# Removal of the partial-phase debugging path and of the separate launch helper; program construction moved into the entry function

A Trainium2 kernel in raw Bass, reviewed for correctness before it was run.

## The reference

~~~python
import numpy as np
import jax
import jax.numpy as jnp
def _softmax(x, axis=-1):
    return jax.nn.softmax(x, axis=axis)
def _gelu(x):
    return jax.nn.gelu(x, approximate=True)
def _silu(x):
    return jax.nn.silu(x)
def _sigmoid(x):
    return jax.nn.sigmoid(x)
def _layernorm(x, axis=-1, eps=1e-05):
    m = jnp.mean(x, axis=axis, keepdims=True)
    v = jnp.var(x, axis=axis, keepdims=True)
    return (x - m) / jnp.sqrt(v + eps)
def _scatter_add(tgt, idx, src, axis=0):
    return tgt.at[idx].add(src)
def _segment_sum(src, seg, n):
    return jax.ops.segment_sum(src, seg, n)
kernel_name = 'mk_seq_preln_d2_jaxref_r8_aef635'
def setup_inputs(seed: int=0):
    np.random.seed(seed)
    _w = jnp.asarray
    def _L0_attn_setup():
        import jax, jax.numpy as jnp
        import numpy as np
        BH = 32
        BW = 32
        key = jax.random.key(seed)
        k1, k2, k3, k4 = jax.random.split(key, 4)
        B, S, K, N = (2, 256, 512, 512)
        data = jax.random.normal(k1, (B, S, K), dtype=jnp.float32)
        weight = jax.random.normal(k2, (N, K), dtype=jnp.float32) * 0.02
        bias = jax.random.normal(k3, (N,), dtype=jnp.float32) * 0.02
        Nb, Kb = (N // BH, K // BW)
        block_on = jax.random.uniform(k4, (Nb, Kb)) < 0.3
        mask = jnp.repeat(jnp.repeat(block_on, BH, axis=0), BW, axis=1).astype(jnp.int32)
        return {'data': data, 'mask': mask, 'weight': weight, 'bias': bias}
    _L0_attn_in = _L0_attn_setup()
    def _L0_ffn_setup():
        import jax, jax.numpy as jnp
        import numpy as np
        K_TOP = 8
        key = jax.random.key(seed)
        k1, k2, k3 = jax.random.split(key, 3)
        B, S, H, E = (4, 512, 512, 64)
        hidden_states = jax.random.normal(k1, (B, S, H), dtype=jnp.float32)
        router_weight = jax.random.normal(k2, (E, H), dtype=jnp.float32)
        router_bias = jnp.zeros((E,), dtype=jnp.float32)
        expert_bias = jax.random.normal(k3, (E, H), dtype=jnp.float32) * 0.1
        return {'hidden_states': hidden_states, 'router_weight': router_weight, 'router_bias': router_bias, 'expert_bias': expert_bias}
    _L0_ffn_in = _L0_ffn_setup()
    def _L1_attn_setup():
        import jax, jax.numpy as jnp
        import numpy as np
        B, S, HID = (1, 256, 512)
        H, HK, D = (32, 8, 128)
        L = D // 4
        key = jax.random.key(seed)
        ks = jax.random.split(key, 7)
        s = 0.02
        return {'hidden_states': jax.random.normal(ks[0], (B, S, HID), jnp.float32), 'Wq': jax.random.normal(ks[1], (H * D, HID), jnp.float32) * s, 'Wk_down': jax.random.normal(ks[2], (HK * L, HID), jnp.float32) * s, 'Wv_down': jax.random.normal(ks[3], (HK * L, HID), jnp.float32) * s, 'Wk_up': jax.random.normal(ks[4], (HK * D, HK * L), jnp.float32) * s, 'Wv_up': jax.random.normal(ks[5], (HK * D, HK * L), jnp.float32) * s, 'Wo': jax.random.normal(ks[6], (HID, H * D), jnp.float32) * s}
    _L1_attn_in = _L1_attn_setup()
    def _L1_ffn_setup():
        import jax, jax.numpy as jnp
        import numpy as np
        HIDDEN = 512
        INTER = 1376
        BATCH, SEQ = (2, 256)
        def _ternary(key, shape):
            return jax.random.randint(key, shape, -1, 2).astype(jnp.float32)
        key = jax.random.key(seed)
        kx, kg, ku, kd = jax.random.split(key, 4)
        x = jax.random.normal(kx, (BATCH, SEQ, HIDDEN), dtype=jnp.float32)
        gate_w = _ternary(kg, (INTER, HIDDEN))
        up_w = _ternary(ku, (INTER, HIDDEN))
        down_w = _ternary(kd, (HIDDEN, INTER))
        gate_scale = jnp.float32(0.02)
        up_scale = jnp.float32(0.02)
        down_scale = jnp.float32(0.02)
        return {'x': x, 'gate_w': gate_w, 'up_w': up_w, 'down_w': down_w, 'gate_scale': gate_scale, 'up_scale': up_scale, 'down_scale': down_scale}
    _L1_ffn_in = _L1_ffn_setup()
    _d = {'L0_attn_data': _L0_attn_in['data'], 'L0_attn_mask': _L0_attn_in['mask'], 'L0_attn_weight': _L0_attn_in['weight'], 'L0_attn_bias': _L0_attn_in['bias'], 'L0_ffn_router_weight': _L0_ffn_in['router_weight'], 'L0_ffn_router_bias': _L0_ffn_in['router_bias'], 'L0_ffn_expert_bias': _L0_ffn_in['expert_bias'], 'L1_attn_Wq': _L1_attn_in['Wq'], 'L1_attn_Wk_down': _L1_attn_in['Wk_down'], 'L1_attn_Wv_down': _L1_attn_in['Wv_down'], 'L1_attn_Wk_up': _L1_attn_in['Wk_up'], 'L1_attn_Wv_up': _L1_attn_in['Wv_up'], 'L1_attn_Wo': _L1_attn_in['Wo'], 'L1_ffn_gate_w': _L1_ffn_in['gate_w'], 'L1_ffn_up_w': _L1_ffn_in['up_w'], 'L1_ffn_down_w': _L1_ffn_in['down_w'], 'L1_ffn_gate_scale': _L1_ffn_in['gate_scale'], 'L1_ffn_up_scale': _L1_ffn_in['up_scale'], 'L1_ffn_down_scale': _L1_ffn_in['down_scale']}
    _x0 = _d['L0_attn_data']
    _d['L0_attn_data'] = jax.random.normal(jax.random.fold_in(jax.random.key(seed), 1), (8, 256, 512), dtype=_x0.dtype)
    del _x0
    return _d
def reference(L0_attn_data, L0_attn_mask, L0_attn_weight, L0_attn_bias, L0_ffn_router_weight, L0_ffn_router_bias, L0_ffn_expert_bias, L1_attn_Wq, L1_attn_Wk_down, L1_attn_Wv_down, L1_attn_Wk_up, L1_attn_Wv_up, L1_attn_Wo, L1_ffn_gate_w, L1_ffn_up_w, L1_ffn_down_w, L1_ffn_gate_scale, L1_ffn_up_scale, L1_ffn_down_scale):
    def _L0_attn_ref(data, mask, weight, bias):
        import jax, jax.numpy as jnp
        import numpy as np
        BH = 32
        BW = 32
        N, K = weight.shape
        Nb, Kb = (N // BH, K // BW)
        bm = mask.reshape(Nb, BH, Kb, BW).sum(axis=(1, 3)) > 0
        wb = weight.reshape(Nb, BH, Kb, BW) * bm[:, None, :, None].astype(weight.dtype)
        w = wb.reshape(N, K)
        out = jnp.einsum('bsk,nk->bsn', data, w) + bias
        return out
    def _L0_ffn_ref(hidden_states, router_weight, router_bias, expert_bias):
        import jax, jax.numpy as jnp
        import numpy as np
        K_TOP = 8
        B, S, H = hidden_states.shape
        E = router_weight.shape[0]
        T = B * S
        flat = hidden_states.reshape(T, H)
        logits = jnp.einsum('th,eh->te', flat, router_weight) + router_bias
        scores = jax.nn.softmax(logits, axis=-1)
        topk_w, topk_idx = jax.lax.top_k(scores, K_TOP)
        w_sum = topk_w.sum(axis=-1, keepdims=True)
        w_dense = jnp.zeros((T, E), dtype=scores.dtype).at[jnp.arange(T)[:, None], topk_idx].add(topk_w)
        bias_mix = jnp.einsum('te,eh->th', w_dense, expert_bias)
        out = flat * w_sum + bias_mix
        return out.reshape(B, S, H)
    def _L1_attn_ref(hidden_states, Wq, Wk_down, Wv_down, Wk_up, Wv_up, Wo):
        import jax, jax.numpy as jnp
        import numpy as np
        B, S, HID = (1, 256, 512)
        H, HK, D = (32, 8, 128)
        L = D // 4
        b, s, _ = hidden_states.shape
        q = (hidden_states @ Wq.T).reshape(b, s, H, D).transpose(0, 2, 1, 3)
        kc = (hidden_states @ Wk_down.T).reshape(b, s, HK, L).transpose(0, 2, 1, 3)
        vc = (hidden_states @ Wv_down.T).reshape(b, s, HK, L).transpose(0, 2, 1, 3)
        lat = jnp.concatenate([kc, vc], axis=-1).reshape(b, s, HK * 2 * L)
        k_cmp, v_cmp = jnp.split(lat, 2, axis=-1)
        k = (k_cmp @ Wk_up.T).reshape(b, s, HK, D).transpose(0, 2, 1, 3)
        v = (v_cmp @ Wv_up.T).reshape(b, s, HK, D).transpose(0, 2, 1, 3)
        n_rep = H // HK
        k = jnp.repeat(k, n_rep, axis=1)
        v = jnp.repeat(v, n_rep, axis=1)
        scale = 1.0 / jnp.sqrt(jnp.asarray(D, hidden_states.dtype))
        scores = jnp.einsum('bhqd,bhkd->bhqk', q, k) * scale
        causal = jnp.tril(jnp.ones((s, s), dtype=bool))
        scores = jnp.where(causal, scores, jnp.asarray(-1000000000.0, scores.dtype))
        attn = jax.nn.softmax(scores, axis=-1)
        out = jnp.einsum('bhqk,bhkd->bhqd', attn, v)
        out = out.transpose(0, 2, 1, 3).reshape(b, s, H * D)
        return out @ Wo.T
    def _L1_ffn_ref(x, gate_w, up_w, down_w, gate_scale, up_scale, down_scale):
        import jax, jax.numpy as jnp
        import numpy as np
        HIDDEN = 512
        INTER = 1376
        BATCH, SEQ = (2, 256)
        def _ternary(key, shape):
            return jax.random.randint(key, shape, -1, 2).astype(jnp.float32)
        gate = jnp.einsum('bsh,ih->bsi', x, gate_w) * gate_scale
        up = jnp.einsum('bsh,ih->bsi', x, up_w) * up_scale
        inter = jax.nn.silu(gate) * up
        out = jnp.einsum('bsi,hi->bsh', inter, down_w) * down_scale
        return out
    x = L0_attn_data
    x = x + _L0_attn_ref(_layernorm(x, axis=-1), L0_attn_mask, L0_attn_weight, L0_attn_bias)
    x = x + _L0_ffn_ref(_layernorm(x, axis=-1), L0_ffn_router_weight, L0_ffn_router_bias, L0_ffn_expert_bias)
    x = x + _L1_attn_ref(_layernorm(x, axis=-1), L1_attn_Wq, L1_attn_Wk_down, L1_attn_Wv_down, L1_attn_Wk_up, L1_attn_Wv_up, L1_attn_Wo)
    x = x + _L1_ffn_ref(_layernorm(x, axis=-1), L1_ffn_gate_w, L1_ffn_up_w, L1_ffn_down_w, L1_ffn_gate_scale, L1_ffn_up_scale, L1_ffn_down_scale)
    return x
_drawn_inputs = setup_inputs
def setup_inputs(seed=0):
    import zlib
    import numpy as np
    out = dict(_drawn_inputs(seed))
    spreads = {'L0_ffn_router_bias': (0.0, 0.8)}
    factors = {'L0_attn_bias': 2.882,
     'L1_attn_Wq': 8.0,
     'L1_attn_Wk_down': 5.614,
     'L1_attn_Wv_down': 5.745,
     'L1_attn_Wk_up': 8.0,
     'L1_attn_Wv_up': 3.996,
     'L1_attn_Wo': 3.992,
     'L1_ffn_gate_w': 19.719,
     'L1_ffn_up_w': 6.836,
     'L1_ffn_down_w': 6.833}
    for name, (base, spread) in spreads.items():
        noise = np.random.default_rng([zlib.crc32(name.encode()), seed]).standard_normal(out[name].shape)
        drawn = base * np.exp(spread * noise) if base else spread * noise
        out[name] = jnp.asarray(drawn.astype(out[name].dtype))
    for name, factor in factors.items():
        out[name] = (out[name] * factor).astype(out[name].dtype)
    return out
~~~

## The kernel before

This version passed the check below.

Parts that the change does not touch are left out, as marked.

~~~python
from contextlib import ExitStack
import concourse.bass as bass
from concourse import mybir
F32 = mybir.dt.float32
F32R = mybir.dt.float32r
I32 = mybir.dt.int32
ALU = mybir.AluOpType
ACT = mybir.ActivationFunctionType
AX_X = mybir.AxisListType.X
P = 128
HID = 512
KC = HID // P
BATCH, SEQ = 8, 256
TOKENS = BATCH * SEQ
TILES = TOKENS // P
EXPERTS = 64
BLOCK = 32
EPS = 1e-5
KV_HEADS = 8
GROUP = 4
HEAD = 128
LATENT = 32
PAIRS = BATCH // 2
PAIR = 2 * SEQ
SCALE = float(HEAD) ** -0.5
MASKED = -1.0e30
INTER = 1376
CHUNKS = -(-INTER // P)
GROUPS = TILES // 4
HI, LO = 0, 1
PASSES = ((HI, HI), (LO, HI), (HI, LO))
def known(t):
    return isinstance(t, int)
def skewed(eng, depth, body):
    first = depth + depth % 2 + 2
    for i in range(first):
        body(i, i % 2, lambda k, i=i: i - k >= 0)
    with eng.Fori(first // 2, TILES // 2) as j:
        for par in range(2):
            body(2 * j + par, par, lambda k: True)
    for i in range(TILES, TILES + depth):
        body(i, i % 2, lambda k, i=i: i - k < TILES)
class LayerNorm:
    def __init__(self, sb, sem, name, half, ready):
        self.bn = sb(f"bn_{name}", [P, 2, 6])
        self.mv = sb(f"mv_{name}", [P, 2, 2])
        self.mean = sb(f"mean_{name}", [P, TILES])
        self.ve = sb(f"ve_{name}", [P, TILES])
        self.rstd = sb(f"rstd_{name}", [P, TILES])
        self.half = half
        self.ready = ready
        self.bn_done = sem(f"bn_done_{name}")
        self.mv_done = sem(f"mv_done_{name}")
        self.ve_done = sem(f"ve_done_{name}")
        self.rstd_done = sem(f"rstd_done_{name}")
    def stats(self, dve, src, t, par):
        dve.bn_stats(self.bn[:, par, :], src).then_inc(self.bn_done, 1)
    def aggregate(self, dve, t, par):
        wait_alone(dve, self.bn_done, t + 1, self.ready)
        dve.bn_aggr(self.mv[:, par, :], self.bn[:, par, :]).then_inc(self.mv_done, 1)
    def variance(self, dve, t, par):
        dve.wait_ge(self.mv_done, t + 1)
        dve.tensor_copy(self.mean[:, bass.ds(t, 1)], self.mv[:, par, 0:1])
        dve.tensor_scalar(self.ve[:, bass.ds(t, 1)], self.mv[:, par, 1:2], EPS, None, ALU.add).then_inc(self.ve_done, 1)
    def power(self, pool, t):
        pool.wait_ge(self.ve_done, t + 1)
        pool.tensor_tensor(self.rstd[:, bass.ds(t, 1)], self.ve[:, bass.ds(t, 1)], self.half, ALU.pow).then_inc(self.rstd_done, 1)
    def apply(self, dve, out, src, t):
        dve.wait_ge(self.ve_done, t + 1)
        dve.wait_ge(self.rstd_done, t + 1)
        return dve.tensor_scalar(out, src, self.mean[:, bass.ds(t, 1)], self.rstd[:, bass.ds(t, 1)], ALU.subtract, ALU.mult)
def wait_alone(eng, done, value, ready):
    if not known(value):
        eng.lower_val(value)
    eng.wait_ge(ready, 1)
    eng.wait_ge(done, value)
def hi_part(act, parts, src):
    return act.activation(parts[HI], src, ACT.Copy)
def lo_part(dve, parts, src):
    return dve.tensor_tensor(parts[LO], src, parts[HI].bitcast(F32), ALU.subtract)
def build(nc, x_in, mask_t, w0_t, bias0, router_t, router_bias, expert_bias, kv_down_t, k_up_t, v_up_t,
          wq_g, wo_g, gate_c, up_c, down_c, scales, out, phases=4):
    whole = ExitStack()
    def sem(name):
        return whole.enter_context(nc.semaphore(name))
    def sb(name, shape, dt=F32, stack=whole):
        return stack.enter_context(nc.sbuf_tensor(name, shape, dt))
    def ps(name, shape, stack):
        return stack.enter_context(nc.psum_tensor(name, shape, F32))
    def split(name, shape, stack=whole):
        return [sb(name + "_hi", shape, F32R, stack), sb(name + "_lo", shape, F32R, stack)]
    k_scr = nc.dram_tensor("k_scratch", [KV_HEADS, 2, P, TOKENS], F32, kind="Internal").ap()
    v_scr = nc.dram_tensor("v_scratch", [KV_HEADS, PAIRS, 2, P, 4, HEAD], F32, kind="Internal").ap()
    with whole:
        x = sb("x", [P, TILES, HID])
        ident = sb("ident", [P, P])
        half = sb("half", [P, 1])
        consts = sem("consts")
        ln = [LayerNorm(sb, sem, f"ln{n}", half[:, 0:1], consts) for n in range(4)]
        block_sparse_linear(nc, sem, sb, ps, split, x, ident, half, consts, ln[0], x_in, mask_t, w0_t, bias0)
        if phases >= 1:
            routed_bias(nc, sem, sb, ps, split, x, ident, ln[1], router_t, router_bias, expert_bias)
        if phases >= 2:
            with ExitStack() as held:
                h3 = split("h3", [P, KC, TOKENS], held)
                normalize_for_attention(nc, sem, sb, ps, x, ident, ln[2], h3)
                keys_and_values(nc, sem, sb, ps, split, ident, h3, kv_down_t, k_up_t, v_up_t, k_scr, v_scr)
                if phases >= 3:
                    attention(nc, sem, sb, ps, split, x, ident, h3, wq_g, wo_g, k_scr, v_scr)
        if phases >= 4:
            feed_forward(nc, sem, sb, ps, split, x, ident, ln[3], gate_c, up_c, down_c, scales, out)
        else:
            s_dbg = sem("s_dbg")
            with nc.Block() as block:
                @block.sync
                def _(sp):
                    for t in range(TILES):
                        sp.dma_start(out[t * P:(t + 1) * P, :], x[:, t, :]).then_inc(s_dbg, 16)
                    sp.wait_ge(s_dbg, 16 * TILES)
def block_sparse_linear(nc, sem, sb, ps, split, x, ident, half, consts, ln, x_in, mask_t, w0_t, bias0):
    with ExitStack() as st:
        mask = sb("mask", [P, KC, HID], I32, st)
        w_raw = sb("w0_raw", [P, KC, HID], F32, st)
        w0 = split("w0", [P, KC, HID], st)
        bias = sb("bias0", [P, HID], F32, st)
        same_block = sb("same_block", [P, P], F32, st)
        row_sums = sb("row_sums", [P, KC * HID // BLOCK], F32, st)
        block_on = sb("block_on", [P, KC * HID // BLOCK], F32, st)
        h = sb("h0", [P, 2, HID], F32, st)
        ht = [split(f"h0t{n}", [P, KC, P], st) for n in range(2)]
        ps_t = ps("a_ps_t", [P, 2, HID], st)
        ps_y = ps("a_ps_y", [P, 2, HID], st)
        ps_b = ps("a_ps_b", [P, HID], st)
        x_loaded = [sem(f"a_x_loaded{n}") for n in range(2)]
        mask_loaded, w_loaded, bias_loaded = sem("a_mask_loaded"), sem("a_w_loaded"), sem("a_bias_loaded")
        block_zeroed = sem("a_block_zeroed")
        zeroed, const_done = sem("a_zeroed"), sem("a_const_done")
        rows_done, blocks_done, on_done, masked = sem("a_rows_done"), sem("a_blocks_done"), sem("a_on_done"), sem("a_masked")
        w_hi_done, w_lo_done = sem("a_w_hi_done"), sem("a_w_lo_done")
        h_done, t_done, hi_done, lo_done = sem("a_h_done"), sem("a_t_done"), sem("a_hi_done"), sem("a_lo_done")
        y_done, xb_done, x_done = sem("a_y_done"), sem("a_xb_done"), sem("a_x_done")
        with nc.Block() as block:
            @block.sync
            def _(sp):
                def load(t, par):
                    if not known(t) or t >= 2:
                        sp.wait_ge(x_loaded[par], 8 * (t - par))
                    sp.dma_start(x[:, bass.ds(t, 1), :], x_in[bass.ds(t * P, P), :].rearrange("(a p) f -> p a f", a=1)).then_inc(x_loaded[par], 16)
                load(0, 0)
                load(1, 1)
                with sp.Fori(1, TILES // 2) as j:
                    load(2 * j, 0)
                    load(2 * j + 1, 1)
            @block.scalar
            def _(act):
                act.dma_start(mask[:, :, :], mask_t.rearrange("(c p) n -> p c n", p=P)).then_inc(mask_loaded, 16)
                act.dma_start(w_raw[:, :, :], w0_t.rearrange("(c p) n -> p c n", p=P)).then_inc(w_loaded, 16)
                act.dma_start(bias[:, :], bias0.partition_broadcast(P)).then_inc(bias_loaded, 16)
                act.wait_ge(masked, 1)
                hi_part(act, [w[:, :, :] for w in w0], w_raw[:, :, :]).then_inc(w_hi_done, 1)
                def body(i, par, live):
                    if live(1):
                        t, pt = i - 1, (par - 1) % 2
                        act.wait_ge(t_done, t + 1)
# ... lines 165 to 169 left out
            def _(pool):
                pool.memset(half[:, :], -0.5).then_inc(zeroed, 1)
                pool.memset(ident[:, :], 0.0).then_inc(zeroed, 1)
                pool.wait_ge(zeroed, 2)
                pool.affine_select(out=ident[:, :], in_=ident[:, :], compare_op=ALU.not_equal, fill=1.0, base=0,
                                   pattern=[[-1, P]], channel_multiplier=1).then_inc(consts, 1)
                pool.wait_ge(consts, 1)
# ... lines 177 to 227 left out
            def _(pe):
# ... lines 229 to 233 left out
                def body(i, par, live):
# ... lines 235 to 244 left out
                    if live(1):
# ... lines 246 to 249 left out
                        for c in range(KC):
                            last = pe.transpose(ps_t[:, pt, c * P:(c + 1) * P], h[:, pt, c * P:(c + 1) * P], ident[:, :])
                        last.then_inc(t_done, 1)
                skewed(pe, 2, body)
def routed_bias(nc, sem, sb, ps, split, x, ident, ln, router_t, router_bias, expert_bias):
    with ExitStack() as st:
        router = sb("router", [P, KC, EXPERTS], F32, st)
        r_bias = sb("r_bias", [P, EXPERTS], F32, st)
# ... lines 258 to 265 left out
        rest = sb("r_rest", [P, 2, EXPERTS], F32, st)
        top_sum = sb("r_top_sum", [P, TILES], F32, st)
        inv_total = sb("r_inv_total", [P, TILES], F32, st)
        chosen = sb("r_chosen", [P, 2, P], F32, st)
        chosen_t = sb("r_chosen_t", [P, 2, P], F32, st)
        hh = sb("h1_again", [P, HID], F32, st)
        mix = sb("r_mix", [P, HID], F32, st)
        ps_t = ps("b_ps_t", [P, 2, HID], st)
        ps_l = ps("b_ps_l", [P, 2, HID], st)
        ps_c = ps("b_ps_c", [P, 2, HID], st)
        ps_m = ps("b_ps_m", [P, 2, HID], st)
        loaded, zeroed = sem("b_loaded"), sem("b_zeroed")
        h_done, t_done, ht_done = sem("b_h_done"), sem("b_t_done"), sem("b_ht_done")
# ... lines 279 to 281 left out
        hh_done, u_done, x_done = sem("b_hh_done"), sem("b_u_done"), sem("b_x_done")
        with nc.Block() as block:
            @block.sync
            def _(sp):
                sp.dma_start(router[:, :, :], router_t.rearrange("(c p) n -> p c n", p=P)).then_inc(loaded, 16)
                sp.dma_start(r_bias[:, :], router_bias.partition_broadcast(P)).then_inc(loaded, 16)
                sp.dma_start(e_bias[0:EXPERTS, :], expert_bias).then_inc(loaded, 16)
            @block.gpsimd
            def _(pool):
# ... lines 291 to 378 left out
            def _(pe):
                pe.wait_ge(loaded, 48)
                pe.wait_ge(zeroed, 2)
                def body(i, par, live):
# ... lines 383 to 397 left out
                    if live(3):
                        t, pt = i - 3, (par - 3) % 2
                        pe.wait_ge(chosen_done, t + 1)
                        if not known(t) or t >= 2:
                            pe.wait_ge(ctc_done, t - 1)
                        pe.transpose(ps_c[:, pt, 0:P], chosen[:, pt, :], ident[:, :]).then_inc(ct_done, 1)
                    if live(1):
                        t, pt = i - 1, (par - 1) % 2
# ... lines 406 to 408 left out
                        for c in range(KC):
                            last = pe.transpose(ps_t[:, pt, c * P:(c + 1) * P], h[:, pt, c * P:(c + 1) * P], ident[:, :])
                        last.then_inc(t_done, 1)
                skewed(pe, 4, body)
def normalize_for_attention(nc, sem, sb, ps, x, ident, ln, h3):
    with ExitStack() as st:
        h = sb("h2", [P, 2, HID], F32, st)
        ps_t = ps("c_ps_t", [P, 2, HID], st)
        h_done, t_done, hi_done, lo_done = sem("c_h_done"), sem("c_t_done"), sem("c_hi_done"), sem("c_lo_done")
        def transposed(pt):
            return ps_t[:, pt, :].rearrange("p (c n) -> p c n", c=KC)
        with nc.Block() as block:
            @block.gpsimd
            def _(pool):
# ... lines 423 to 427 left out
            def _(act):
                def body(i, par, live):
                    if live(1):
                        t, pt = i - 1, (par - 1) % 2
                        act.wait_ge(t_done, t + 1)
                        hi_part(act, [p[:, :, bass.ds(t * P, P)] for p in h3], transposed(pt)).then_inc(hi_done, 1)
                skewed(act, 1, body)
            @block.vector
            def _(dve):
                def body(i, par, live):
                    if live(0):
                        ln.stats(dve, x[:, bass.ds(i, 1), :], i, par)
                    if live(2):
                        t, pt = i - 2, par
                        dve.wait_ge(hi_done, t + 1)
                        lo_part(dve, [p[:, :, bass.ds(t * P, P)] for p in h3], transposed(pt)).then_inc(lo_done, 1)
                    if live(0):
                        ln.aggregate(dve, i, par)
# ... lines 446 to 454 left out
            def _(pe):
                def body(i, par, live):
                    if live(1):
# ... lines 458 to 461 left out
                        for c in range(KC):
                            last = pe.transpose(ps_t[:, pt, c * P:(c + 1) * P], h[:, pt, c * P:(c + 1) * P], ident[:, :])
                        last.then_inc(t_done, 1)
                skewed(pe, 1, body)
def kv_tasks():
    tasks = []
    for quad in range(2):
# ... lines 469 to 472 left out
        tasks += down[0:4] + flip[0:2] + down[4:6] + flip[2:4] + down[6:8] + flip[4:6] + keys[0:2] + flip[6:8] + keys[2:] + values
    return tasks
def keys_and_values(nc, sem, sb, ps, split, ident, h3, kv_down_t, k_up_t, v_up_t, k_scr, v_scr):
    SPAN = 4 * SEQ
    BANKS, STAGES = 8, 4
# ... lines 478 to 484 left out
    stage_count = {n: k for k, n in enumerate(stage_order)}
    with ExitStack() as st:
        down_w = split("down_w", [P, KC, 2 * KV_HEADS * LATENT], st)
        up_w = [split(f"up_w{n}", [P, 2, KV_HEADS * HEAD], st) for n in range(2)]
        raw = sb("kv_raw", [P, 2, HID], F32, st)
        z = sb("kv_z", [P, 2, KV_HEADS, 2, 2 * LATENT], F32, st)
        latent = split("latent", [P, 4, 4, KV_HEADS, BLOCK], st)
        stage = [split(f"kv_stage{n}", [P, HID], st) for n in range(STAGES)]
        bank = ps("kv_banks", [P, BANKS, HID], st)
        raw_loaded = [sem(f"kv_raw_loaded{n}") for n in range(2)]
        w_hi_done, w_lo_done = sem("kv_w_hi_done"), sem("kv_w_lo_done")
        task_done, z_done, hi_done, lo_done = sem("kv_task_done"), sem("kv_z_done"), sem("kv_hi_done"), sem("kv_lo_done")
        stored = [sem(f"kv_stored{n}") for n in range(STAGES)]
        pieces = []
        down_rows = kv_down_t.rearrange("(c p) n -> c p n", p=P)
        for c in range(KC):
            pieces.append((down_rows[c], [w[:, c, :] for w in down_w]))
        for n, up_t in enumerate((k_up_t, v_up_t)):
            up_rows = up_t.rearrange("(c p) n -> c p n", p=P)
            for c in range(2):
# ... lines 505 to 507 left out
        def freed(eng, n):
            before = n - BANKS
            if before >= 0:
                if before in down_count:
                    eng.wait_ge(z_done, down_count[before])
                else:
                    eng.wait_ge(lo_done, lo_count[before])
        def outlet(n):
            kind, quad, a, b = tasks[n]
            src = bank[:, n % BANKS, :]
            if kind == "C":
                return ([p[:, a, :, 4 * b:4 * b + 4, :].rearrange("p b h m -> p h b m") for p in latent],
                        src.rearrange("p (h b m) -> p h b m", h=4, b=4))
            return [p[:, :] for p in stage[stage_count[n] % STAGES]], src
        with nc.Block() as block:
            @block.sync
            def _(sp):
                for n, (src, _) in enumerate(pieces):
# ... lines 526 to 528 left out
                for k, n in enumerate(stage_order):
                    kind, quad, a, b = tasks[n]
                    sp.wait_ge(lo_done, lo_count[n])
                    if k >= STAGES:
                        sp.wait_ge(stored[k % STAGES], 32 * (k // STAGES))
                    for part in (HI, LO):
                        src = stage[k % STAGES][part][:, :].bitcast(F32)
                        if kind == "K":
                            pair = 2 * quad + a
                            sp.dma_start(k_scr[b, part, :, pair * PAIR:(pair + 1) * PAIR], src).then_inc(stored[k % STAGES], 16)
                        else:
                            pair = 2 * quad + a // 4
                            sp.dma_start(v_scr[4 * b:4 * b + 4, pair, part, :, a % 4, :].rearrange("g p d -> p g d"),
                                         src.rearrange("p (g d) -> p g d", g=4)).then_inc(stored[k % STAGES], 16)
                for k in range(STAGES):
                    sp.wait_ge(stored[k], 32 * (len(stage_order) // STAGES))
            @block.scalar
            def _(act):
                for n, (_, parts) in enumerate(pieces):
                    act.wait_ge(raw_loaded[n % 2], 16 * (n // 2 + 1))
                    hi_part(act, parts, raw[:, n % 2, :]).then_inc(w_hi_done, 1)
                for n, (kind, quad, a, b) in enumerate(tasks):
                    act.wait_ge(task_done, n + 1)
                    if kind == "Z":
                        before = [at[("C", q, jp, 1)] for q, jp in [(quad, a // 2 - 2) if a >= 4 else (quad - 1, a // 2 + 2)] if q >= 0]
                        if before:
                            act.wait_ge(task_done, before[0] + 1)
                        act.activation(z[:, a // 2 % 2, :, a % 2, :].rearrange("p h (t l) -> p h t l", t=2),
                                       bank[:, n % BANKS, :].rearrange("p (t h l) -> p h t l", t=2, h=KV_HEADS), ACT.Copy).then_inc(z_done, 1)
                    else:
                        if kind == "C" and quad == 1:
                            act.wait_ge(task_done, at[("K", 0, 1, KV_HEADS - 1) if a < 2 else ("V", 0, 7, 1)] + 1)
                        k = stage_count.get(n, 0)
                        if k >= STAGES:
# ... lines 563 to 575 left out
            def _(pe):
                for n, (kind, quad, a, b) in enumerate(tasks):
                    freed(pe, n)
                    out = bank[:, n % BANKS, :]
                    if kind == "Z":
                        if n == 0:
                            pe.wait_ge(w_lo_done, KC)
                        for c in range(KC):
                            for m, (u, v) in enumerate(PASSES):
                                tokens = h3[u][:, c, quad * SPAN:(quad + 1) * SPAN].rearrange("p (n j) -> p n j", j=8)[:, :, a]
                                last = pe.matmul(out, tokens, down_w[v][:, c, :], start=(c == 0 and m == 0), stop=(c == KC - 1 and m == 2))
                    elif kind == "C":
                        pe.wait_ge(z_done, down_count[at[("Z", quad, 2 * a + 1, 0)]])
                        for h in range(4):
                            last = pe.transpose(out[:, h * P:(h + 1) * P], z[:, a % 2, 4 * b + h, :, :].rearrange("p j l -> p (j l)"), ident[:, :])
                    elif kind == "K":
                        if (a, b) == (0, 0):
                            pe.wait_ge(w_lo_done, KC + 4)
                            pe.wait_ge(lo_done, lo_count[at[("C", quad, 1, 1)]])
                        for c in range(2):
                            for m, (u, v) in enumerate(PASSES):
                                last = pe.matmul(out, up_w[0][u][:, c, b * HEAD:(b + 1) * HEAD],
                                                 latent[v][:, c, 2 * a:2 * a + 2, :, :].rearrange("p b h m -> p (b h m)"),
                                                 start=(c == 0 and m == 0), stop=(c == 1 and m == 2))
                    else:
                        if (a, b) == (0, 0):
                            pe.wait_ge(w_lo_done, KC + 8)
# ... lines 603 to 609 left out
def attention(nc, sem, sb, ps, split, x, ident, h3, wq_g, wo_g, k_scr, v_scr):
    HEADS = 2 * GROUP
    with ExitStack() as st:
# ... lines 613 to 621 left out
        inv_sum = sb("inv_sum", [P, 2, GROUP, 2], F32, st)
        prob_t = split("prob_t", [P, 3, GROUP * P], st)
        o = [split(f"o{n}", [P, 2, GROUP, P], st) for n in range(2)]
        causal = sb("causal", [P, 2 * P], F32, st)
        ps_s = ps("ps_s", [P, 2, HID], st)
        ps_q = ps("ps_q", [P, 2, HID], st)
        ps_t = ps("ps_t", [P, 2, HID], st)
        ps_o = ps("ps_o", [P, 2, HID], st)
        k_loaded, v_loaded, raw_loaded = sem("k_loaded"), sem("v_loaded"), sem("raw_loaded")
        mask_zero, mask_done = sem("mask_zero"), sem("mask_done")
# ... lines 632 to 639 left out
        UNITS = PAIRS * KV_HEADS
        LAST = KV_HEADS - 1
        def groups(eng, group):
            group(0, True, False)
            with eng.Fori(1, LAST) as g:
                group(g, False, False)
            group(LAST, False, True)
        with nc.Block() as block:
            @block.sync
            def _(sp):
                def load_raw(src, sets):
# ... lines 651 to 653 left out
                def group(g, first, last):
                    for p in range(PAIRS):
# ... lines 656 to 658 left out
                        for part in (HI, LO):
                            sp.dma_start(k[part][:, :].bitcast(F32), k_scr[bass.ds(g, 1), part, :, p * PAIR:(p + 1) * PAIR].rearrange("a p n -> p (a n)")).then_inc(k_loaded, 16)
                        if not (first and p == 0):
                            sp.wait_ge(pv_done, 4 * u)
                        for part in (HI, LO):
                            sp.dma_start(v[part][:, :, :].bitcast(F32), v_scr[bass.ds(g, 1), p, part, :, :, :].rearrange("a p t d -> p (a t) d")).then_inc(v_loaded, 16)
                        if p == 0:
                            load_raw(wo_g[bass.ds(g, 1), :, :, :].rearrange("a p h n -> p (a h) n"), 2 * g + 1)
                        if p == 1 and not last:
                            load_raw(wq_g[bass.ds(g + 1, 1), :, :, :].rearrange("a p c n -> p (a c) n"), 2 * g + 2)
                load_raw(wq_g[0, :, :, :], 0)
                groups(sp, group)
            @block.gpsimd
# ... lines 672 to 824 left out
            def _(pe):
                def project_query(h, pair):
                    for c in range(KC):
                        for n, (a, b) in enumerate(PASSES):
                            last = pe.matmul(ps_q[:, h % 2, :], wq[a][:, c, h * HEAD:(h + 1) * HEAD], h3[b][:, c, pair * PAIR:(pair + 1) * PAIR],
                                             start=(c == 0 and n == 0), stop=(c == KC - 1 and n == 2))
                    last.then_inc(q_done, 1)
                def group(g, first, last):
                    for p in range(PAIRS):
# ... lines 834 to 847 left out
                        def query(h):
                            if not more:
                                return
                            if h == 0 and p == PAIRS - 1:
                                pe.wait_ge(w_lo, 4 * (2 * g + 2) + 4)
                            if h < 2:
                                if not start:
                                    pe.wait_ge(y_read, 4 * u - 1 + h)
                            else:
                                pe.wait_ge(q_read, GROUP * (u + 1) + h - 1)
                            project_query(h, (p + 1) % PAIRS)
                        def flip(b, blk):
# ... lines 860 to 864 left out
                            for h in range(GROUP):
                                done = pe.transpose(ps_t[:, (b + blk) % 2, h * P:(h + 1) * P], prob[:, b, h, blk * P:(blk + 1) * P], ident[:, :])
                            done.then_inc(t_done, 1)
                        def values(b):
# ... lines 869 to 879 left out
                        def output(b, half):
                            if b == 0 and half == 0 and p == 0:
                                pe.wait_ge(w_lo, 4 * (2 * g + 1) + 4)
                            if b == 0:
                                if more:
                                    pe.wait_ge(q_read, GROUP * (u + 1) + 3 + half)
                                else:
                                    pe.wait_ge(y_read, 4 * u - 1 + half)
                            else:
                                pe.wait_ge(y_read, 4 * u + 1 + half)
                            pe.wait_ge(o_lo, 4 * u + 2 * b + half + 1)
# ... lines 891 to 919 left out
def feed_forward(nc, sem, sb, ps, split, x, ident, ln, gate_c, up_c, down_c, scales, out):
    with ExitStack() as st:
        gate = split("gate", [P, CHUNKS, KC, P], st)
        up = split("up", [P, CHUNKS, KC, P], st)
        down = split("down", [P, CHUNKS, HID], st)
        raw = [sb(f"f_raw{n}", [P, HID], F32, st) for n in range(3)]
        h = sb("h3n", [P, 4, HID], F32, st)
        ht = split("h3t", [P, KC, 4 * P], st)
        act_buf = sb("f_act", [P, 4 * P], F32, st)
        inner = [split(f"inner{n}", [P, 4 * P], st) for n in range(2)]
        scale = sb("f_scale", [P, 3], F32, st)
        ps_r = ps("f_ps_r", [P, 4, HID], st)
        ps_y = ps("f_ps_y", [P, 4, HID], st)
        raw_loaded = [sem(f"f_raw_loaded{n}") for n in range(3)]
        scale_loaded = sem("f_scale_loaded")
# ... lines 935 to 939 left out
        LAST = GROUPS - 1
        weights = (gate, up, down)
        FLIP = 2 * CHUNKS
        def groups(eng, group):
            group(0, True, False)
            with eng.Fori(1, LAST) as g:
                group(g, False, False)
            group(LAST, False, True)
        def piece(w, c):
            if w is down:
                return [part[:, c, :] for part in w]
            return [part[:, c, :, :].rearrange("p c n -> p (c n)") for part in w]
        with nc.Block() as block:
            @block.sync
            def _(sp):
                sp.dma_start(scale[:, :], scales.partition_broadcast(P)).then_inc(scale_loaded, 16)
                for c in range(CHUNKS):
                    for n, src in enumerate((gate_c, up_c, down_c)):
                        if c:
                            sp.wait_ge(w_lo, 3 * (c - 1) + n + 1)
# ... lines 960 to 965 left out
                groups(sp, group)
                sp.wait_ge(stored, 16 * TILES)
            @block.gpsimd
            def _(pool):
# ... lines 970 to 974 left out
            def _(act):
                def flipped(g):
                    for tt in range(4):
                        act.wait_ge(t_done, 4 * g + tt + 1)
                        ring = tt if known(g) and g == 0 else (FLIP + tt) % 4
                        hi_part(act, [w[:, :, tt * P:(tt + 1) * P] for w in ht], ps_r[:, ring, :].rearrange("p (c n) -> p c n", c=KC)).then_inc(h_hi, 1)
                def weight_hi(c):
# ... lines 982 to 1006 left out
            def _(dve):
# ... lines 1008 to 1017 left out
                def flipped(g):
                    for tt in range(4):
                        dve.wait_ge(h_hi, 4 * g + tt + 1)
                        ring = tt if known(g) and g == 0 else (FLIP + tt) % 4
                        lo_part(dve, [w[:, :, tt * P:(tt + 1) * P] for w in ht], ps_r[:, ring, :].rearrange("p (c n) -> p c n", c=KC)).then_inc(h_lo, 1)
                def weight_lo(c):
# ... lines 1024 to 1053 left out
            def _(pe):
                def flip(g):
                    for tt in range(4):
                        pe.wait_ge(h_done, 4 * g + tt + 1)
                        ring = tt if known(g) and g == 0 else (FLIP + tt) % 4
                        if not known(g) or g >= 1:
                            pe.wait_ge((silu_done, prod_done)[tt % 2], CHUNKS * g - (1 if tt < 2 else 0))
                        for c in range(KC):
                            last = pe.transpose(ps_r[:, ring, c * P:(c + 1) * P], h[:, tt, c * P:(c + 1) * P], ident[:, :])
                        last.then_inc(t_done, 1)
                def project(w, c, bank, done):
                    for k in range(KC):
                        for n, (a, b) in enumerate(PASSES):
                            last = pe.matmul(ps_r[:, bank, :], w[a][:, c, k, :], ht[b][:, k, :], start=(k == 0 and n == 0), stop=(k == KC - 1 and n == 2))
                    last.then_inc(done, 1)
                def multiply_down(g, c, first):
                    pe.wait_ge(inner_lo, CHUNKS * g + c + 1)
                    if first:
                        pe.wait_ge(w_lo, 3 * c + 3)
                    for tt in range(4):
                        if c == 0 and not first:
                            pe.wait_ge(x_done, 4 * (g - 1) + tt + 1)
                        for n, (a, b) in enumerate(PASSES):
                            last = pe.matmul(ps_y[:, tt, :], inner[c % 2][a][:, tt * P:(tt + 1) * P], down[b][:, c, :],
                                             start=(c == 0 and n == 0), stop=(c == CHUNKS - 1 and n == 2))
                        if c == CHUNKS - 1:
                            last.then_inc(y_done, 1)
                    if c < CHUNKS - 1:
                        last.then_inc(down_used, 1)
                def group(g, first, last):
                    for c in range(CHUNKS):
                        if c == 0:
                            pe.wait_ge(h_lo, 4 * g + 4)
                        for n, (w, read, done) in enumerate(((gate, silu_done, gate_done), (up, prod_done, up_done))):
                            if first:
                                pe.wait_ge(w_lo, 3 * c + n + 1)
                            if c >= 2:
                                pe.wait_ge(read, CHUNKS * g + c - 1)
                            project(w, c, (2 * c + n) % 4, done)
                        if c >= 1:
                            multiply_down(g, c - 1, first)
                    if not last:
                        flip(g + 1)
                    multiply_down(g, CHUNKS - 1, first)
                flip(0)
                groups(pe, group)
_DTYPES = {"float32": F32, "int32": I32}
def launch(arrays, phases=4):
    import concourse.bacc as bacc
    nc = bacc.Bacc("TRN2", target_bir_lowering=False, num_devices=1)
    args = [nc.dram_tensor(name, a.shape, _DTYPES[str(a.dtype)], kind="ExternalInput").ap() for name, a in arrays.items()]
    out = nc.dram_tensor("out", (TOKENS, HID), F32, kind="ExternalOutput").ap()
    build(nc, *args, out, phases=phases)
    return nc
def lay_out(inputs):
    import numpy as np
    def a(name):
        return np.asarray(inputs[name])
    def rows(w, n):
        return np.ascontiguousarray(w.T.reshape(-1, P, n, w.shape[0] // n).transpose(2, 1, 0, 3))
    def padded(w):
        return np.concatenate([w, np.zeros((CHUNKS * P - INTER, w.shape[1]), w.dtype)], axis=0)
    arrays = {
        "in_x": a("L0_attn_data").reshape(TOKENS, HID),
        "in_mask_t": a("L0_attn_mask").T,
        "in_w0_t": a("L0_attn_weight").T,
        "in_bias0": a("L0_attn_bias"),
        "in_router_t": a("L0_ffn_router_weight").T,
        "in_router_bias": a("L0_ffn_router_bias"),
        "in_expert_bias": a("L0_ffn_expert_bias"),
        "in_kv_down_t": np.concatenate([a("L1_attn_Wk_down").T, a("L1_attn_Wv_down").T], axis=1),
        "in_k_up_t": a("L1_attn_Wk_up").T,
        "in_v_up_t": a("L1_attn_Wv_up").T,
        "in_wq_g": rows(a("L1_attn_Wq"), KV_HEADS),
        "in_wo_g": a("L1_attn_Wo").T.reshape(KV_HEADS, GROUP, HEAD, HID).transpose(0, 2, 1, 3),
        "in_gate_c": rows(padded(a("L1_ffn_gate_w")), CHUNKS).reshape(CHUNKS, P, HID),
        "in_up_c": rows(padded(a("L1_ffn_up_w")), CHUNKS).reshape(CHUNKS, P, HID),
        "in_down_c": padded(a("L1_ffn_down_w").T).reshape(CHUNKS, P, HID),
        "in_scales": np.stack([a("L1_ffn_gate_scale"), a("L1_ffn_up_scale"), a("L1_ffn_down_scale")]),
    }
    return {name: np.ascontiguousarray(v) for name, v in arrays.items()}
def kernel(**inputs):
    from concourse.bass_utils import run_bass_kernel_spmd
    arrays = lay_out(inputs)
    nc = launch(arrays)
    result = run_bass_kernel_spmd(nc, [arrays], core_ids=[0])
    return result.results[0]["out"].reshape(BATCH, SEQ, HID)
~~~

## The change

The change drops the `phases` argument that let the program stop after an early layer and dump `x`. The four layers are now always built in order. The `launch` helper and its `_DTYPES` table are folded into `kernel`, and the DRAM input dtypes come from the numpy arrays through `mybir.dt.from_np`. The instructions sent to the engines are meant to stay the same.

~~~diff
--- before.py
+++ after.py
@@ -78,9 +78,9 @@
     return act.activation(parts[HI], src, ACT.Copy)
 def lo_part(dve, parts, src):
     return dve.tensor_tensor(parts[LO], src, parts[HI].bitcast(F32), ALU.subtract)
 def build(nc, x_in, mask_t, w0_t, bias0, router_t, router_bias, expert_bias, kv_down_t, k_up_t, v_up_t,
-          wq_g, wo_g, gate_c, up_c, down_c, scales, out, phases=4):
+          wq_g, wo_g, gate_c, up_c, down_c, scales, out):
     whole = ExitStack()
     def sem(name):
         return whole.enter_context(nc.semaphore(name))
     def sb(name, shape, dt=F32, stack=whole):
@@ -97,27 +97,15 @@
         half = sb("half", [P, 1])
         consts = sem("consts")
         ln = [LayerNorm(sb, sem, f"ln{n}", half[:, 0:1], consts) for n in range(4)]
         block_sparse_linear(nc, sem, sb, ps, split, x, ident, half, consts, ln[0], x_in, mask_t, w0_t, bias0)
-        if phases >= 1:
-            routed_bias(nc, sem, sb, ps, split, x, ident, ln[1], router_t, router_bias, expert_bias)
-        if phases >= 2:
-            with ExitStack() as held:
-                h3 = split("h3", [P, KC, TOKENS], held)
-                normalize_for_attention(nc, sem, sb, ps, x, ident, ln[2], h3)
-                keys_and_values(nc, sem, sb, ps, split, ident, h3, kv_down_t, k_up_t, v_up_t, k_scr, v_scr)
-                if phases >= 3:
-                    attention(nc, sem, sb, ps, split, x, ident, h3, wq_g, wo_g, k_scr, v_scr)
-        if phases >= 4:
-            feed_forward(nc, sem, sb, ps, split, x, ident, ln[3], gate_c, up_c, down_c, scales, out)
-        else:
-            s_dbg = sem("s_dbg")
-            with nc.Block() as block:
-                @block.sync
-                def _(sp):
-                    for t in range(TILES):
-                        sp.dma_start(out[t * P:(t + 1) * P, :], x[:, t, :]).then_inc(s_dbg, 16)
-                    sp.wait_ge(s_dbg, 16 * TILES)
+        routed_bias(nc, sem, sb, ps, split, x, ident, ln[1], router_t, router_bias, expert_bias)
+        with ExitStack() as held:
+            h3 = split("h3", [P, KC, TOKENS], held)
+            normalize_for_attention(nc, sem, sb, ps, x, ident, ln[2], h3)
+            keys_and_values(nc, sem, sb, ps, split, ident, h3, kv_down_t, k_up_t, v_up_t, k_scr, v_scr)
+            attention(nc, sem, sb, ps, split, x, ident, h3, wq_g, wo_g, k_scr, v_scr)
+        feed_forward(nc, sem, sb, ps, split, x, ident, ln[3], gate_c, up_c, down_c, scales, out)
 def block_sparse_linear(nc, sem, sb, ps, split, x, ident, half, consts, ln, x_in, mask_t, w0_t, bias0):
     with ExitStack() as st:
         mask = sb("mask", [P, KC, HID], I32, st)
         w_raw = sb("w0_raw", [P, KC, HID], F32, st)
@@ -1096,16 +1084,8 @@
                         flip(g + 1)
                     multiply_down(g, CHUNKS - 1, first)
                 flip(0)
                 groups(pe, group)
-_DTYPES = {"float32": F32, "int32": I32}
-def launch(arrays, phases=4):
-    import concourse.bacc as bacc
-    nc = bacc.Bacc("TRN2", target_bir_lowering=False, num_devices=1)
-    args = [nc.dram_tensor(name, a.shape, _DTYPES[str(a.dtype)], kind="ExternalInput").ap() for name, a in arrays.items()]
-    out = nc.dram_tensor("out", (TOKENS, HID), F32, kind="ExternalOutput").ap()
-    build(nc, *args, out, phases=phases)
-    return nc
 def lay_out(inputs):
     import numpy as np
     def a(name):
         return np.asarray(inputs[name])
@@ -1132,9 +1112,13 @@
         "in_scales": np.stack([a("L1_ffn_gate_scale"), a("L1_ffn_up_scale"), a("L1_ffn_down_scale")]),
     }
     return {name: np.ascontiguousarray(v) for name, v in arrays.items()}
 def kernel(**inputs):
+    import concourse.bacc as bacc
     from concourse.bass_utils import run_bass_kernel_spmd
+    nc = bacc.Bacc("TRN2", target_bir_lowering=False, num_devices=1)
     arrays = lay_out(inputs)
-    nc = launch(arrays)
+    args = [nc.dram_tensor(name, a.shape, mybir.dt.from_np(a.dtype), kind="ExternalInput").ap() for name, a in arrays.items()]
+    out = nc.dram_tensor("out", (TOKENS, HID), F32, kind="ExternalOutput").ap()
+    build(nc, *args, out)
     result = run_bass_kernel_spmd(nc, [arrays], core_ids=[0])
     return result.results[0]["out"].reshape(BATCH, SEQ, HID)
~~~

## The check

The check is the build for the chip, then a run in the instruction-level simulator with its race detector on. The run must end, and the outputs must be finite and agree with the reference within bounds. The ways it can end:

A. it passes
B. a data race: two accesses to the same memory (SBUF, PSUM or DRAM) that nothing orders, a PSUM bank conflict among them
C. a semaphore race: a wait that different increments can meet, or an increment or clear that is not ordered with a wait and can change what the wait sees
D. deadlock or hang: instructions wait on each other for ever, whether the build finds the cycle, the simulator stops, or the run times out
E. NaN or inf turns up in an output or on the way
F. wrong values: finite, but they differ from the reference by more than the check allows
G. a read of memory that was never written or still holds another tile's data, or an access out of bounds
H. the build refuses the kernel: no space, an operand or instruction that the hardware rules do not allow, or a check of the builder such as low-precision accumulation
I. the chip stops the program with an error

## The review, before the run

**Instruction stream.** The old `kernel` called `launch(arrays)` with the default `phases=4`. That value took every `phases >= n` branch and never the `else` that allocated `s_dbg`. The new `build` calls the same functions in the same order with the same arguments: `block_sparse_linear`, `routed_bias`, `normalize_for_attention`, `keys_and_values`, `attention`, `feed_forward`. No engine body, wait, increment or access pattern lies inside a changed hunk.

**Lifetime of `h3`.** The re-indentation could do damage here, because SBUF space depends on where `held` closes.
- `h3` is two parts of 4 × 2048 fp32, which is 64 KiB per partition.
- In `feed_forward`, `gate`, `up` and `down` are two parts each of 11 × 512 fp32, which is 132 KiB in all.
- `x` adds 32 KiB, `ht` 16, `h` 8, `inner` 8, `raw` 6 and `act_buf` 2. That makes 204 KiB, plus about 2 KiB of small tensors.
- The Trainium skill's SBUF page gives about 208 KiB usable per partition, so `h3` must be gone by then.
- The new `feed_forward(...)` line sits at the indentation of `with ExitStack() as held:`, outside it, so `h3` is released first, as before. `attention` is inside the block, so its reads of `h3` are still covered.
- `x`, `ident`, `half` and the four `LayerNorm` objects belong to `whole` and stay live to the end.

**PSUM.** `routed_bias`, `keys_and_values`, `attention` and `feed_forward` each take eight banks from their own stack and release them on return. The call nesting is unchanged, so no two of them overlap.

**Semaphores.** All are entered on `whole`. `s_dbg` was never created at `phases=4`, so the count and order of allocations do not change. A sample count still closes. `load` in the first layer waits for `8 * (t - par)`, which at t=2 is 16, one DMA's increment. At t=14 it is 112, seven DMAs of 16. `feed_forward` still ends with `sp.wait_ge(stored, 16 * TILES)`, so the output stores are waited for.

**Argument binding.** `build` now takes `nc`, sixteen inputs from `x_in` to `scales`, then `out`. `lay_out` returns sixteen entries, `in_x` to `in_scales`, in that order, and its final dict comprehension keeps the order. `build(nc, *args, out)` therefore binds each name to the same tensor as before. No call with `phases=` remains.

**Names in scope.** `mybir` is imported at module level by `from concourse import mybir`. `bacc` is imported inside `kernel` before use. `nc` is created before `lay_out`, which is pure numpy and does not use it. `args` and `out` are defined before `build`. `_DTYPES` has no remaining user.

**Dtypes.** The old table accepted only "float32" and "int32" and would have raised on anything else. The previous version ran, so every array is one of those two. `mybir.dt.from_np(a.dtype)` should give `F32` for the floats and `I32` for `in_mask_t`. The DMA into `mask`, an `I32` tile, then has matching dtypes and no cast on the ACT queue. The F32R tiles are still loaded through `.bitcast(F32)` in code that did not change.

**Output.** The name "out", shape `(TOKENS, HID)`, dtype and kind are as before, and so is the reshape of `result.results[0]["out"]`.

**Numerics and uninitialised reads.** The host layout, including the zero rows that pad 1376 to 1408, is untouched. The split passes, masks and layer norms are untouched too. Nothing new is read before it is written.

**Least trusted place.** This is `mybir.dt.from_np`, the only call the earlier version did not make. If it were missing or returned another enumeration, the build would stop at the first `dram_tensor`. It is handed a genuine numpy dtype of a common kind, and its name matches the use.

Chances: A 0.96, B 0.005, C 0.005, D 0.005, E 0.002, F 0.005, G 0.003, H 0.013, I 0.002.

Forecast: A

## The result

The version passed the check.

## Which parts matter

Each of these was run through the same check:

- the change without its part at lines 82 to 82 (from `wq_g, wo_g, gate_c, up_c, down_c, scales, out, phases=4):`) of the kernel before: passed the check
- the change without its part at lines 1100 to 1107 (from `_DTYPES = {"float32": F32, "int32": I32}`) of the kernel before: passed the check

## Why

The version passed. It holds because the change removes only branches that the entry function never took, and moves the construction of the program without altering what is constructed.

**Control flow.** The old `kernel` called `launch(arrays)`, so `phases` kept its default of 4. With 4, `if phases >= 1` through `if phases >= 4` were all taken, and the `else` with `s_dbg` was not. The new `build` makes the same six calls in the same order with the same arguments. The only engine body among the changed lines is the removed `x` dump in the `else` that was not taken, so every wait and increment that the passing version built is still there.

**Lifetime of `h3`.** This is the place where a re-indentation could have done harm.
- `h3 = split("h3", [P, KC, TOKENS], held)` is two parts of 4 × 2048 fp32, or 64 KiB per partition.
- `feed_forward` holds about 204 KiB together with `x`: 132 for the weights, 32 for `x`, 16 for `ht`, and the rest as the review lists.
- The Trainium skill's SBUF page gives about 208 KiB usable per partition.
- The new `feed_forward(...)` line stands at the level of `with ExitStack() as held:`, so `h3` is released first.
- One more level of indentation would put the sum near 268 KiB. By this arithmetic the allocation could not succeed (not run).
- The opposite slip, `attention` moved outside the block, would let it read `h3` after its space had been given back (not run).

**Argument binding.** `build(nc, *args, out)` binds by position. `args` follows the order of the dict from `lay_out`, sixteen entries from `in_x` to `in_scales`. The signature has sixteen input names from `x_in` to `scales`, then `out`. A parameter moved here would have bound tensors to the wrong names, and one dropped would have raised a Python error for too many arguments (not run).

**Input dtypes.** `mybir.dt.from_np(a.dtype)` replaces `_DTYPES[str(a.dtype)]`. The old table knew only "float32" and "int32", and the earlier version passed, so only those two occur. The pass shows that `from_np` exists and gives types that the build accepts and the kernel computes correctly with. That matters for `mask`, an `I32` tile that is filled by a plain DMA from `mask_t`.

**What the two partial runs show.** Leaving out the part at line 82 keeps `phases=4` in the signature of `build`. The version still passes, because nothing passes or reads that argument any more. Leaving out the part at lines 1100 to 1107 keeps `_DTYPES` and `launch`. That passes too, although this `launch` calls `build(nc, *args, out, phases=phases)` on a signature without `phases`. Nothing calls `launch`, so the mismatched call is never reached. Both removals are therefore clean-up that does not affect the result. Restoring `launch` as the entry path while keeping the new signature would raise a Python error at the call, before the body of `build` ran (not run).

**What is not settled.** No run isolates the re-indented body of `build`, or the new lines in `kernel`. Their correctness rests on reading and on the pass of the whole version. Many engine bodies are left out above. Their safety rests on the earlier pass and on their being untouched.

## On a chip

The simulator pass does not show the kernel's timing on a chip, or whether hardware-only effects touch it. The changed lines issue the same work as the earlier version, by the code, so they should add no new risk of that kind. No chip run is shown for either version.

## The review in hindsight

The review was right. Its deciding step was to fix the value of `phases` on the path actually used ("The old `kernel` called `launch(arrays)` with the default `phases=4`") and to follow each branch from there. That reduced the diff to three questions: scope, binding and dtype.

It closed the scope question with numbers, comparing the 204 KiB held during the last layer, `x` included, and the 64 KiB of `h3` with the space available. It closed binding by counting sixteen names on each side. It gave `mybir.dt.from_np` as the least trusted place, which was reasonable as the only call without a passing run behind it, and the pass cleared it.

Its line "No call with `phases=` remains" covered the one call that the shorter signature of `build` would have broken. The run that kept `launch` shows that the mismatch is harmless while nothing calls it. One sentence was too broad: the removed `else` did hold a sync-engine body with a DMA and a wait, but that branch was not built at `phases=4`.

## What to carry to other kernels

When a change strips debugging switches, evaluate the switch at the value the entry function really uses and check that the remaining calls match in order and arguments. Then check which `with` block each re-indented call ends up in, because that decides when SBUF is released, and add up the bytes against the usable space per partition. Where arguments are unpacked by position, count both lists and compare their order. Here a parameter that nothing reads and a function that nothing calls could each be kept without changing the outcome, as the two partial runs show; confirm first that they really are unused.
